# A change to a kernel

A Trainium2 kernel in raw Bass. Each change is traced through the code before it is run; then its result is given, and at the end why.

## The inputs

From the reference program:

~~~python
kernel_name = 'mk_seq_postln_d1_jaxref_r4_b829c3'
~~~

The reference program's inputs, by name, type and shape:

~~~text
L0_attn_x: float32 [8, 512, 256]
L0_attn_norm1_w: float32 [256]
L0_attn_norm1_b: float32 [256]
L0_attn_gate_w: float32 [256, 512]
L0_attn_gate_b: float32 [512]
L0_attn_state_w: float32 [256, 256]
L0_attn_state_b: float32 [256]
L0_attn_out_w: float32 [256, 256]
L0_attn_out_b: float32 [256]
L0_attn_norm2_w: float32 [256]
L0_attn_norm2_b: float32 [256]
L0_attn_mlp_w1: float32 [256, 1024]
L0_attn_mlp_b1: float32 [1024]
L0_attn_mlp_w2: float32 [1024, 256]
L0_attn_mlp_b2: float32 [256]
L0_ffn_ln_gamma: float32 [256]
L0_ffn_ln_beta: float32 [256]
L0_ffn_abel_w: float32 [256, 256]
L0_ffn_abel_b: float32 [256]
L0_ffn_moe_gate_w: float32 [256, 8]
L0_ffn_moe_gate_b: float32 [8]
L0_ffn_ew1: float32 [8, 256, 512]
L0_ffn_eb1: float32 [8, 512]
L0_ffn_ew2: float32 [8, 512, 256]
L0_ffn_eb2: float32 [8, 256]
L0_ffn_gens: float32 [3, 256, 256]
L0_ffn_gc_w: float32 [512, 1]
L0_ffn_gc_b: float32 [1]
~~~

## The kernel

This version passes the check below. Parts that the changes do not touch are left out, as marked.

~~~python
import concourse.bass as bass
from concourse import mybir
from contextlib import ExitStack
F32 = mybir.dt.float32
BF16 = mybir.dt.bfloat16
I32 = mybir.dt.int32
U32 = mybir.dt.uint32
ALU = mybir.AluOpType
ACT = mybir.ActivationFunctionType
AX = mybir.AxisListType
P = 128
BATCHES, TOKENS, D = 8, 512, 256
KC = D // P
TT = TOKENS // P
HID = 1024
HC = HID // P
EPS = 1e-5
NE, FE = 8, 512
FC = FE // P
NTILES = BATCHES * TT
SLOT = 256
ST = SLOT // P
QT = 2 * NTILES * P // SLOT + NE - 1
REGION = NTILES * P
HOME, FIRST, SECOND_W, MORE_W = D, D + 1, D + 2, D + 3
DG = D + 1
ROW = D + 8
TW = D + NE
NOWHERE = 1 << 20
def wait(eng, sem, value):
# ... lines 31 to 40 stand in the diff
    return last
GENS = 3
SQ_MAX = 20
R177 = 177.0 ** 0.5
C3 = 2.0 / 3.0
C1, C2 = C3 * (1 + R177) / 88, C3 * (1 + R177) / 352
C4 = (-271 + 29 * R177) / (315 * C3)
C5, C6 = 11 * (-1 + R177) / (1260 * C3), 11 * (-9 + R177) / (5040 * C3)
C7 = (89 - R177) / (5040 * C3 * C3)
CY2 = (857 - 58 * R177) / 630
def phase_a(nc, t, kept, scratch, added):
    (ident, gamma, beta, tef, tile_expert, tile_row, nowhere, turnmat) = [kept[n] for n in (
        "ident", "gamma", "beta", "tef", "tile_expert", "tile_row", "nowhere", "turnmat")]
    (words, w1_s, w2_s, ebias, eb1, gc_b, neg_half, eps_t) = [kept[n] for n in (
        "words", "w1_s", "w2_s", "ebias", "eb1", "gc_b", "neg_half", "eps_t")]
    ab_dram, abx_dram, zs_dram, eb_dram = scratch["abel"], scratch["abx"], scratch["zs"], scratch["eb"]
    ctx = ExitStack()
    with ctx:
        def sb(name, shape, dt=F32):
            return ctx.enter_context(nc.sbuf_tensor(name, shape, dt))
        def pb(name, shape, dt=F32):
            return ctx.enter_context(nc.psum_tensor(name, shape, dt))
        used = []
        def sem(name):
            used.append(ctx.enter_context(nc.semaphore(name)))
            return used[-1]
        taken = [0]
        def over_weights(n, dt=F32):
            at = taken[0]
            taken[0] += n
            return words[:, at:at + n].bitcast(dt) if dt != F32 else words[:, at:at + n]
        def tokens_of(x):
            return x.rearrange("p (t d) -> p t d", t=TT)
        def chunks_of(x):
            return x.rearrange("p (k n) -> p k n", k=KC)
        def split_of(x, k):
            return x.rearrange("p (s k n) -> p s k n", s=2, k=k)
        n1w, n1b = sb("n1w", [P, KC]), sb("n1b", [P, KC])
        n2w, n2b = sb("n2w", [P, KC]), sb("n2b", [P, KC])
        gate_b = sb("gate_b", [P, 2 * KC])
        state_b = sb("state_b", [P, KC])
        mlp_b1 = sb("mlp_b1", [P, HC])
        gc1_row = sb("gc1_row", [P, D])
        x1 = sb("x1", [P, TT, D])
        z2 = sb("z2", [P, TT, D])
        state_b_row = x1[:, 0]
        vectors = [(n1w, "n1w"), (n1b, "n1b"), (n2w, "n2w"), (n2b, "n2b"), (gate_b, "gate_b"),
                   (state_b, "state_b"), (mlp_b1, "mlp_b1"), (state_b_row, "state_b_row"), (gamma, "gamma"),
                   (beta, "beta"), (gc1_row, "gc1_row")]
        mean_w = sb("mean_w", [P, 2, KC, P], BF16)
        mlp_w1 = sb("mlp_w1", [P, 2, KC, HID], BF16)
        mlp_w2 = sb("mlp_w2", [P, 2, HC, D], BF16)
        z1 = tokens_of(over_weights(TT * D))
        xn = chunks_of(over_weights(KC * TOKENS))
        xn_s = split_of(over_weights(KC * TOKENS, BF16), KC)
        g, gg = [chunks_of(over_weights(KC * TOKENS)) for _ in range(2)]
        g_s, gg_s = [split_of(over_weights(KC * TOKENS, BF16), KC) for _ in range(2)]
        az, rz = [over_weights(TOKENS) for _ in range(2)]
        delta, decay = [over_weights(TOKENS) for _ in range(2)]
        u, q, y = [chunks_of(over_weights(KC * TOKENS)) for _ in range(3)]
        y_s = split_of(over_weights(KC * TOKENS, BF16), KC)
        gate_w = split_of(over_weights(KC * 2 * D, BF16), KC)
        state_w, out_w = [split_of(over_weights(KC * D, BF16), KC) for _ in range(2)]
        x_ob = tokens_of(over_weights(TT * D))
        weights = [(gate_w, "gate_w", KC, 2 * D), (state_w, "state_w", KC, D), (out_w, "out_w", KC, D),
                   (mlp_w1, "mlp_w1", KC, HID), (mlp_w2, "mlp_w2", HC, D)]
        staged = sb("staged", [P, 2, TT * DG + TT * D])
        mean_full = z2[:, 0].rearrange("p (k n) -> p k n", k=KC)
        mean_col = sb("mean_col", [P, KC])
        mean_b = sb("mean_b", [P, 1])
        tok_f = sb("tok_f", [P, KC, TW])
        tok_h = sb("tok_h", [P, KC, TW + NE], BF16)
        tok_l = sb("tok_l", [P, KC, TW], BF16)
        spare = [sb(f"raw{k}", [P, KC * FE])[:, :] for k in range(2)]
        tok_b = spare[0][0:1, 0:TW]
        tok_bl, bias2 = sb("tok_bl", [1, TW], BF16), sb("bias2", [2, TW + NE], BF16)
        tri, ones = sb("tri", [P, P], BF16), sb("ones", [P, P], BF16)
        ebase = sb("ebase", [P, NE], BF16)
        ones8 = sb("ones8", [P, NE])
        iota8i, iota8 = sb("iota8i", [P, NE], I32), sb("iota8", [P, NE])
# ... lines 121 to 129 left out
        xn2_s = sb("xn2_s", [P, 2, KC, TOKENS], BF16)
# ... lines 131 to 156 left out
        z4T_s = staged[:, 1, TT * DG:TT * DG + TT * D].bitcast(BF16).rearrange("p (k n) -> p k n", k=2 * KC)
# ... lines 158 to 178 left out
        bank = [pb(f"bank{k}", [P, 512]) for k in range(8)]
        def token_pair(k):
            return bank[k][:, :].rearrange("p (t d) -> p t d", t=2)
# ... lines 182 to 188 left out
        zT_done, xn_r, xn_head, xn_tail = [sem(n) for n in ("zT_done", "xn_r", "xn_head", "xn_tail")]
        gate_done, g_r, xg_r, g_head, g_tail, gg_head, gg_tail = [sem(n) for n in (
            "gate_done", "g_r", "xg_r", "g_head", "g_tail", "gg_head", "gg_tail")]
        zz_done, az_r, rz_r, ez_r, lz_r, delta_r, decay_r = [sem(n) for n in (
            "zz_done", "az_r", "rz_r", "ez_r", "lz_r", "delta_r", "decay_r")]
        u_done, b_done, u_r, q_r, y_r, y_head, y_tail = [sem(n) for n in (
            "u_done", "b_done", "u_r", "q_r", "y_r", "y_head", "y_tail")]
        out_done, x1_r = sem("out_done"), sem("x1_r")
# ... lines 197 to 199 left out
        z2T_done, xn2_r, xn2_head, xn2_tail = [sem(n) for n in ("z2T_done", "xn2_r", "xn2_head", "xn2_tail")]
        m_done, hf_r, h_head, h_tail, o_done, v_r = [sem(n) for n in (
            "m_done", "hf_r", "h_head", "h_tail", "o_done", "v_r")]
# ... lines 203 to 205 left out
        z4T_done, z4T_head, z4T_tail, ab_done, gelu_r, part_r, abx_r, abx_stored = [sem(n) for n in (
            "z4T_done", "z4T_head", "z4T_tail", "ab_done", "gelu_r", "part_r", "abx_r", "abx_stored")]
# ... lines 208 to 224 left out
        def fold_bank(m):
            return bank[(0, 1, 5, 4)[m % 4] if m < 4 * FC else (6, 7, 0, 1, 5, 4)[(m - 4 * FC) % 6]]
        def branch_bank(j, n):
            return bank[(2, 3, 6, 7)[n] if j == LAST else n]
        def turn_banks(j):
            return (6, 7) if j == LAST else (2, 3)
        def mat(k):
            return bank[k][:, :].rearrange("p (c d) -> p c d", c=KC)
        block = ctx.enter_context(nc.Block())
        @block.sync
        def _(sp):
# ... lines 236 to 238 left out
            def lay_biases(i, par):
                wait(sp, x1_r, 2 * i)
                sp.dma_start(x_ob[:, :, :], row4("out_b_row")).then_inc(ob_set, 16)
                wait(sp, v_r, 2 * (i - 1))
# ... lines 243 to 263 left out
            sp.dma_start(tok_f[:, :, D:TW], t["mgw"].rearrange("(k p) n -> p k n", p=P)).then_inc(tok_in, 16)
            sp.dma_start(tok_b[:, 0:D], t["abel_b"][0:1, :]).then_inc(tok_in, 16)
            sp.dma_start(tok_b[:, D:TW], t["mgb"][0:1, :]).then_inc(tok_in, 16)
# ... lines 267 to 288 left out
            for i in range(BATCHES):
# ... lines 290 to 303 left out
                if i == 0:
                    sp.wait_ge(bias_r, 3)
                    sp.dma_start(bias2[1:2, 0:TW], tok_bl[:, :]).then_inc(bias_set, 16)
# ... lines 307 to 409 left out
        def _(act):
# ... lines 411 to 420 left out
            def norm1(i):
                for c in range(KC):
                    act.wait_ge(zT_done, 2 * i + c + 1)
                    wait(act, xg_r, i)
                    wait(act, xn_tail, i)
                    nc.scalar.activation(xn[:, c], bank[6 + c if i == 0 else c][:, :], ACT.Identity,
# ... lines 427 to 444 left out
            def token_weights():
                act.wait_ge(tok_in, 64)
                for k in range(KC):
                    nc.scalar.activation(tok_h[:, k, 0:TW], tok_f[:, k], ACT.Copy, scale=gamma[:, k:k + 1])\
                        .then_inc(tok_head, 1)
            def silus(i, cs):
                for c in cs:
                    act.wait_ge(gate_done, 4 * i + c + 1)
                    wait(act, g_tail if c < KC else gg_tail, i)
                    dst = g if c < KC else gg
                    nc.scalar.activation(dst[:, c % KC], bank[c][:, :], ACT.Silu,
# ... lines 456 to 460 left out
            def norm2(j):
                for c in range(KC):
                    act.wait_ge(z2T_done, 2 * j + c + 1)
                    wait(act, xn2_tail, j)
                    nc.scalar.activation(xn2[:, c], bank[5 + c][:, :], ACT.Identity, bias=n2b[:, c:c + 1],
                                         scale=n2w[:, c:c + 1]).then_inc(xn2_r, 1)
            def magnitudes(i):
                act.wait_ge(zz_done, i + 1)
                wait(act, delta_r, i)
                nc.scalar.activation(az[:, :], bank[4][:, :], ACT.Abs, bias=mean_b[:, :]).then_inc(az_r, 1)
                nc.scalar.activation(rz[:, :], bank[4][:, :], ACT.Relu, bias=mean_b[:, :]).then_inc(rz_r, 1)
# ... lines 472 to 481 left out
            def gap_exps(j):
                act.wait_ge(gap_r, j + 1)
                at = slice(j * TT, (j + 1) * TT)
                nc.scalar.activation(td[:, at], td[:, at], ACT.Exp).then_inc(gap_exp, 1)
# ... lines 486 to 496 left out
            def gelus(j, ks):
                for k in ks:
                    act.wait_ge(m_done, HC * j + k + 1)
                    wait(act, h_tail, HC * j + k + 1 - HR)
                    nc.scalar.activation(hf[:, k % HR], bank[5 + (2 + k) % 3][:, :], ACT.Gelu,
# ... lines 502 to 504 left out
            def y_heads(i):
                for c in range(KC):
                    act.wait_ge(y_r, 2 * i + c + 1)
                    wait(act, out_done, 2 * i)
                    nc.scalar.activation(y_s[:, 0, c], y[:, c], ACT.Copy).then_inc(y_head, 1)
            def z4_heads(j):
                wait(act, ab_done, TT * j)
                for c in range(KC):
                    act.wait_ge(z4T_done, KC * j + c + 1)
                    nc.scalar.activation(z4T_s[:, c], bank[turn_banks(j)[c]][:, :], ACT.Copy).then_inc(z4T_head, 1)
            def branch_gelus(j):
# ... lines 516 to 518 left out
                for n in range(TT):
                    act.wait_ge(ab_done, TT * j + n + 1)
                    nc.scalar.activation(abel[j % 2][:, n, 0:D], branch_bank(j, n)[:, 0:D], ACT.Gelu).then_inc(gelu_r, 1)
# ... lines 522 to 567 left out
        def _(dve):
# ... lines 569 to 592 left out
            def stt(dst, x, c, z):
                return nc.vector.scalar_tensor_tensor(dst, x, c, z, ALU.mult, ALU.add)
# ... lines 595 to 600 left out
            def normalise(dst, src, mv, rs, done):
                for n in range(TT):
                    nc.vector.tensor_scalar(dst[:, n], src[:, n], mv[:, n, 0:1], rs[:, n:n + 1],
                                            ALU.subtract, ALU.mult).then_inc(done, 1)
            def split(dst, src, head, tail, b):
                nc.vector.tensor_copy(dst[:, 0], src).then_inc(head, 1)
                dve.wait_ge(head, b + 1)
                nc.vector.tensor_tensor(dst[:, 1], src, dst[:, 0], ALU.subtract).then_inc(tail, 1)
# ... lines 609 to 619 left out
            def norm1_split(i):
                dve.wait_ge(xn_r, 2 * i + 2)
                wait(dve, zz_done, i)
                split(xn_s, xn[:, :, :], xn_head, xn_tail, i)
# ... lines 624 to 701 left out
            def gate_column():
                dve.wait_ge(turnmat_r, 2)
                for k in range(KC):
                    at = turnmat[:, k, k * P:(k + 1) * P]
                    nc.vector.tensor_tensor(at, at, ident[:, :], ALU.add).then_inc(plus_one, 1)
# ... lines 707 to 712 left out
            def turned_biases():
                dve.wait_ge(eb_done, 1)
                nc.vector.tensor_copy(eb2[:, :], bank[4][0:NE, 0:DG]).then_inc(eb_r, 1)
            def w1_tails(es):
                for e in es:
                    at = slice(e * (KC * FE), (e + 1) * (KC * FE))
                    dve.wait_ge(w1_head, e + 1)
                    nc.vector.tensor_tensor(w1_s[:, 1, at], raw[e % RAW], w1_s[:, 0, at], ALU.subtract)\
                        .then_inc(w1_tail, 1)
            def w2_tails(es):
                for m in range(FC * es[0], FC * es[-1] + FC):
                    at = slice(m * DG, (m + 1) * DG)
                    dve.wait_ge(w2_head, m + 1)
                    nc.vector.tensor_tensor(w2_s[:, 1, at], fold_bank(m)[:, 0:DG], w2_s[:, 0, at], ALU.subtract)\
                        .then_inc(w2_tail, 1)
            def token_weights():
                for k in range(KC):
                    dve.wait_ge(tok_head, k + 1)
                    nc.vector.scalar_tensor_tensor(tok_l[:, k], tok_f[:, k], gamma[:, k:k + 1], tok_h[:, k, 0:TW],
                                                   ALU.mult, ALU.subtract).then_inc(tok_r, 1)
                dve.wait_ge(tok_r, KC)
                nc.vector.tensor_copy(tok_h[:, :, TW:TW + NE], tok_l[:, :, D:TW]).then_inc(tok_r, 1)
                dve.wait_ge(bias_done, 1)
                dve.wait_ge(const_r, 3)
                nc.vector.tensor_tensor(tok_b[:, :], tok_b[:, :], bank[5][0:1, 0:TW], ALU.add).then_inc(bias_r, 1)
                dve.wait_ge(bias_r, 1)
                nc.vector.tensor_copy(bias2[0:1, 0:TW], tok_b[:, :]).then_inc(bias_r, 1)
                dve.wait_ge(bias_r, 2)
                nc.vector.tensor_tensor(tok_bl[:, :], tok_b[:, :], bias2[0:1, 0:TW], ALU.subtract)\
# ... lines 742 to 747 left out
            def norm2(j):
                for h in range(2):
                    dve.wait_ge(out_done, 2 * j + h + 1)
                    dve.wait_ge(xob_r, 16 * j + 16)
                    wait(dve, xres_r, 16 * j)
                    nc.vector.tensor_tensor(x1[:, 2 * h:2 * h + 2], token_pair(2 + h), x_ob[:, 2 * h:2 * h + 2],
# ... lines 754 to 760 left out
            def norm2_split(j):
                dve.wait_ge(xn2_r, 2 * j + 2)
                wait(dve, m_done, HC * j)
                split(xn2_s, xn2[:, :, :], xn2_head, xn2_tail, j)
# ... lines 765 to 783 left out
            def scans(i, j):
                for c in range(KC):
                    dve.wait_ge(u_done, 2 * i + c + 1)
                    dve.wait_ge(delta_r, i + 1)
                    wait(dve, q_r, 2 * i)
                    nc.vector.scalar_tensor_tensor(u[:, c], bank[c][:, :], state_b[:, c:c + 1], delta[:, :],
                                                   ALU.add, ALU.mult).then_inc(u_r, 1)
                for c in range(KC):
# ... lines 792 to 794 left out
                    nc.vector.scalar_tensor_tensor(q[:, c], bank[2 + c][:, :], state_b[:, c:c + 1], u[:, c],
                                                   ALU.add, ALU.mult).then_inc(q_r, 1)
                for c in range(KC):
                    dve.wait_ge(q_r, 2 * i + c + 1)
# ... lines 799 to 804 left out
                for c in range(KC):
                    dve.wait_ge(y_head, 2 * i + c + 1)
                    nc.vector.tensor_tensor(y_s[:, 1, c], y[:, c], y_s[:, 0, c], ALU.subtract).then_inc(y_tail, 1)
            def branch_sum(j, par, h):
# ... lines 809 to 812 left out
                nc.vector.tensor_tensor(v[:, 2 * h:2 * h + 2], token_pair(6 + h), x_res[:, par, 2 * h:2 * h + 2],
                                        ALU.add).then_inc(v_r, 1)
            def norm3(j):
                dve.wait_ge(v_r, 2 * j + 2)
# ... lines 817 to 827 left out
            def z4_tails(j):
                for c in range(KC):
                    dve.wait_ge(z4T_head, KC * j + c + 1)
                    nc.vector.tensor_tensor(z4T_s[:, KC + c], bank[turn_banks(j)[c]][:, :], z4T_s[:, c], ALU.subtract)\
                        .then_inc(z4T_tail, 1)
            def logit_rows(j, beside=lambda n: None):
                for n in range(TT):
                    dve.wait_ge(gelu_r, TT * j + n + 1)
                    nc.vector.tensor_copy(logits[:, n], branch_bank(j, n)[:, D:TW]).then_inc(lg_r, 1)
                    beside(n)
                dve.wait_ge(lg_r, 2 * TT * j + TT)
                for n in range(TT):
                    nc.vector.tensor_tensor(logits[:, n], logits[:, n], branch_bank(j, n)[:, TW:TW + NE], ALU.add)\
# ... lines 841 to 874 left out
            def places(j):
                dve.wait_ge(rank_done, j + 1)
                link(nc.vector.tensor_tensor(
                    prod[:, :, :, :].rearrange("p r n e -> p r (n e)"),
                    bank[3 if j == LAST else 4][:, 0:TT * NE].rearrange("p (a m) -> p a m", a=1).to_broadcast([P, 2, TT * NE]),
# ... lines 880 to 889 left out
            def weigh(j):
                at = slice(j * TT, (j + 1) * TT)
# ... lines 892 to 894 left out
                link(nc.vector.tensor_scalar(wv[:, :], td[:, at], 1.0, None, ALU.add))
                link(nc.vector.reciprocal(wv[:, :], wv[:, :]))
                wait(dve, sent[j % 2], 16 * 2 * TT * (j // 2))
                nc.vector.tensor_tensor(tag(SECOND_W), td[:, at], wv[:, :], ALU.mult).then_inc(weight_r, 1)
# ... lines 899 to 982 left out
            gelu_tail(LAST, 0)
            gelu_tail(LAST, 1)
            w1_tails((3,))
            gelu_tail(LAST, 2)
            gelu_tail(LAST, 3)
            z4_tails(LAST - 1)
            w1_tails((4,))
            gelu_tail(LAST, 4)
            gelu_tail(LAST, 5)
            w1_tails((5,))
            gelu_tail(LAST, 6)
            gelu_tail(LAST, 7)
            logit_rows(LAST - 1)
            picked_of(LAST - 1)
            dots(LAST - 1)
            sums(LAST - 1)
            weigh(LAST - 1)
            places(LAST - 1)
            count_on(LAST - 1)
            w1_tails((6,))
            branch_sum(LAST, LAST % 2, 0)
            w1_tails((7,))
            branch_sum(LAST, LAST % 2, 1)
            norm3(LAST)
            w2_tails((0,))
            norm3_rows(LAST)
            w2_tails((1,))
            z4_tails(LAST)
            w2_tails((2,))
            logit_rows(LAST, dot_and_sum)
            picked_of(LAST)
            count_on(LAST)
            weigh(LAST)
            places(LAST)
            w2_tails((3, 4))
            def each_tile(x):
                return x.rearrange("p (a e) -> p a e", a=1).to_broadcast([P, QT, NE])
            def each_query(x):
                return x.rearrange("p (q a) -> p q a", a=1).to_broadcast([P, QT, NE])
            dve.wait_ge(cnt_done, 1)
            link(nc.vector.tensor_copy(cnt[:, :], bank[2][:, 0:NE]),
                 nc.vector.tensor_scalar(first_row[:, :], iota8[:, :], float(REGION), None, ALU.mult))
            link(nc.vector.tensor_tensor(
                over[:, :, :], cnt[:, :].rearrange("p (e a) -> p e a", a=1).to_broadcast([P, NE, 16]),
                iota16[:, :].rearrange("p (a m) -> p a m", a=1).to_broadcast([P, NE, 16]), ALU.is_gt),
                nc.vector.tensor_scalar(last_row[:, :], cnt[:, :], -float(SLOT), 0.0, ALU.add, ALU.max))
            link(nc.vector.reduce_sum(ntile[:, :], over[:, :, :], AX.X),
                 nc.vector.tensor_tensor(last_row[:, :], last_row[:, :], first_row[:, :], ALU.add))
            link(nc.vector.tensor_tensor_scan(cumt[:, :], ones8[:, :], ntile[:, :], 0.0, ALU.mult, ALU.add))
            link(nc.vector.tensor_tensor(base[:, :], cumt[:, :], ntile[:, :], ALU.subtract),
                 nc.vector.tensor_tensor(below[:, :, :], each_tile(cumt[:, :]), each_query(iotaq[:, :]), ALU.is_le))
            link(nc.vector.reduce_sum(tef[:, :], below[:, :, :], AX.X),
                 nc.vector.scalar_tensor_tensor(first_row[:, :], base[:, :], -float(SLOT), first_row[:, :],
                                                ALU.mult, ALU.add))
            link(nc.vector.tensor_scalar(tef[:, :], tef[:, :], float(NE - 1), None, ALU.min))
            w2_tails((5,))
            link(nc.vector.tensor_copy(tile_expert[:, :], tef[:, :]),
                 nc.vector.tensor_tensor(below[:, :, :], each_tile(iota8[:, :]), each_query(tef[:, :]), ALU.is_equal))
            link(nc.vector.tensor_tensor(tprod[:, 0], below[:, :, :], each_tile(first_row[:, :]), ALU.mult),
                 nc.vector.tensor_tensor(tprod[:, 1], below[:, :, :], each_tile(last_row[:, :]), ALU.mult))
            link(nc.vector.reduce_sum(rowf[:, :], tprod[:, 0], AX.X),
                 nc.vector.reduce_sum(limit[:, :], tprod[:, 1], AX.X))
            link(nc.vector.scalar_tensor_tensor(rowf[:, :], iotaq[:, :], float(SLOT), rowf[:, :], ALU.mult, ALU.add))
            link(nc.vector.tensor_tensor(tile_row[:, :], rowf[:, :], limit[:, :], ALU.min),
                 nc.vector.tensor_tensor(shift[:, :], rowf[:, :], limit[:, :], ALU.subtract))
            link(nc.vector.tensor_tensor(
                again[:, :, :], iotap[:, :].rearrange("p (a s) -> p a s", a=1).to_broadcast([P, QT, ST]),
                shift[:, :].rearrange("p (q a) -> p q a", a=1).to_broadcast([P, QT, ST]), ALU.is_lt))
            link(nc.vector.tensor_scalar(nowhere[:, :, :], again[:, :, :], float(NOWHERE), None, ALU.mult))
            w2_tails(range(6, NE))
        @block.tensor
        def _(pe):
            pe.wait_ge(ident_done, 3)
            def turn(src, banks, done):
                for c in range(KC):
                    for n in range(TT):
                        last = nc.tensor.transpose(bank[banks[c]][:, n * P:(n + 1) * P],
                                                   src[:, n, c * P:(c + 1) * P], ident[:, :])
                    last.then_inc(done, 1)
            def turn1(i):
# ... lines 1063 to 1070 stand in the diff
                    split_product(nc, bank[c][:, :], lambda s, k: gate_w[:, s, k, c * P:(c + 1) * P],
                                  lambda s, k: xn_s[:, s, k], KC).then_inc(gate_done, 1)
            def step_size(i):
                wait(pe, az_r, i)
                wait(pe, rz_r, i)
                wait(pe, pos_r, i - LAG)
                if i == 2:
                    pe.wait_ge(eb_r, 1)
                split_product(nc, bank[4][:, :], lambda s, k: mean_w[:, s, k], lambda s, k: xn_s[:, s, k], KC)\
                    .then_inc(zz_done, 1)
            def turn2(j):
                pe.wait_ge(z2_r, TT * j + TT)
                wait(pe, hf_r, HC * j)
                wait(pe, v_r, 2 * j - 1)
                if j == 0:
                    pe.wait_ge(bias_r, 1)
                turn(z2, (5, 6), z2T_done)
            def turn4(j, i):
                pe.wait_ge(z4_r, TT * j + TT)
                if i < BATCHES:
                    pe.wait_ge(g_r, 4 * i + 4)
                elif i == BATCHES:
                    pe.wait_ge(x1_r, 2 * LAST + 2)
                else:
# ... lines 1095 to 1107 stand in the diff
                wait(pe, gelu_r, TT * (i - LAG + 1))
                wait(pe, lg_r, 2 * TT * (i - LAG + 1))
                for c in range(KC):
                    split_product(nc, bank[c][:, :], lambda s, k: state_w[:, s, k, c * P:(c + 1) * P],
                                  lambda s, k: g_s[:, s, k], KC).then_inc(u_done, 1)
                pe.wait_ge(gg_tail, i + 1)
                for c in range(KC):
                    split_product(nc, bank[2 + c][:, :], lambda s, k: state_w[:, s, k, c * P:(c + 1) * P],
                                  lambda s, k: gg_s[:, s, k], KC).then_inc(b_done, 1)
            def mlp_down(j, halves):
                pe.wait_ge(h_tail, HC * j + HC)
                for h in halves:
                    for n in (2 * h, 2 * h + 1):
                        last = split_product(nc, token_pair(6 + h)[:, n % 2], lambda s, k: h_s[:, s, k, n * P:(n + 1) * P],
# ... lines 1122 to 1134 stand in the diff
                    last = nc.tensor.matmul(bank[5][0:1, 0:TW], beta[:, k:k + 1], tok_f[:, k], start=k == 0,
# ... lines 1136 to 1148 stand in the diff
                        pe.wait_ge(x1_r, 2 * LAST + n - KC + 1)
                    if i > BATCHES:
                        pe.wait_ge(gelu_r, TT * j)
                        pe.wait_ge(lg_r, 2 * TT * j)
                    if i >= BATCHES:
                        pe.wait_ge(u_r, 2 * LAST + 2)
                    out = branch_bank(j, n)
                    nc.tensor.matmul(out[:, 0:TW + NE], ones[0:2, :], bias2[:, :], start=True, stop=False)
# ... lines 1157 to 1165 stand in the diff
                pe.wait_ge(rz_r, min(j + LAG, LAST) + 1)
                wait(pe, pos_r, j)
                if j == 0:
                    pe.wait_ge(const_r, 4 + NE + 5)
                if j == LAST:
                    pe.wait_ge(gelu_r, TT * BATCHES)
                out = bank[3 if j == LAST else 4][:, 0:TT * NE].rearrange("p (n e) -> p n e", e=NE)
                nc.tensor.matmul(out, tri[:, :], picked[:, :, :], start=True, stop=False)
                nc.tensor.matmul(out, ones[:, :],
                                 ebase[:, :].rearrange("p (a e) -> p a e", a=1).to_broadcast([P, TT, NE]),
                                 start=False, stop=False)
                for n in range(TT - 1):
                    nc.tensor.matmul(out[:, n + 1:TT], ones[:, :], picked[:, n:n + 1, :].to_broadcast([P, TT - 1 - n, NE]),
                                     start=False, stop=False)
                nc.tensor.matmul(out, ones[:, :], seen[:, j % 2:j % 2 + 1, :].to_broadcast([P, TT, NE]),
                                 start=False, stop=True).then_inc(rank_done, 1)
            def turned_biases():
                pe.wait_ge(turn_r, KC)
                pe.wait_ge(az_r, 2)
                pe.wait_ge(rz_r, 2)
                for k in range(KC):
                    last = nc.tensor.matmul(bank[4][0:NE, 0:DG], eb2t[:, k], turnmat[:, k], start=k == 0,
                                            stop=k == KC - 1)
                last.then_inc(eb_done, 1)
            def fold(e):
                pe.wait_ge(raw_in[(NE + e) % RAW], 16 * ((NE + e) // RAW) + 16)
                w2t = raw[(NE + e) % RAW]
                for c in range(FC):
                    m = FC * e + c
                    if m < 2:
                        pe.wait_ge(gelu_r, TT * (LAST - 1) + m + 1)
                        pe.wait_ge(lg_r, 2 * TT * LAST)
                    elif m == 2:
                        pe.wait_ge(hf_r, HC * BATCHES)
                    elif m == 3:
                        pe.wait_ge(pos_r, LAST)
                    if m < 4 * FC:
                        wait(pe, w2_tail, m - 3)
                    elif m >= 4 * FC + 2:
                        pe.wait_ge(w2_tail, m - 5)
                    for k in range(KC):
                        last = nc.tensor.matmul(fold_bank(m)[:, 0:DG], w2t[:, k * FE + c * P:k * FE + (c + 1) * P],
                                                turnmat[:, k], start=k == 0, stop=k == KC - 1)
                    last.then_inc(fold_done, 1)
            def turn_mat(src, b, done):
                for m in range(KC):
                    for k in range(KC):
                        last = nc.tensor.transpose(mat(b)[:, k, m * P:(m + 1) * P], src[:, m, k * P:(k + 1) * P],
                                                   ident[:, :])
                last.then_inc(done, 1)
            def product(lhsT, rhs, b, done):
                for m in range(KC):
                    for k in range(KC):
                        last = nc.tensor.matmul(mat(b)[:, m], lhsT[:, k, m * P:(m + 1) * P], rhs[:, k],
                                                start=k == 0, stop=k == KC - 1)
                last.then_inc(done, 1)
            def exponential_round(n, lhs, rhs, paired=False):
                for s in range(GENS):
                    if isinstance(n, int) and n == 0:
                        pe.wait_ge(gens_in, 16)
                    else:
                        pe.wait_ge(mat_r, n - GENS + s + 1)
                    turn_mat(lhs[:, s], s, turned)
                for s in range(GENS):
                    pe.wait_ge(aT_r, n + s + 1)
                    if paired:
                        pe.wait_ge(rhs_r, n - GENS + s + 1)
                    product(aT[:, s], rhs[:, s], GENS + s, prod_done)
            def first_pair():
                turn_mat(X[:, 0], 6, pair_turned)
            def first_product():
                pe.wait_ge(pair_r, 1)
                product(aT[:, 0], X[:, 1], 7, pair_done)
            def second_pair():
                pe.wait_ge(turnmat_r, 1)
                turn_mat(L[:, 0], 6, pair_turned)
            def second_product():
                pe.wait_ge(pair_r, 2)
                product(aT[:, 1], X[:, 2], 7, pair_done)
            exponential_round(0, A, A)
            exponential_round(GENS, A2, U, True)
            exponential_round(2 * GENS, L, U, True)
            turn1(0)
            pe.wait_ge(sq_r, 6)
            squarings = pe.value_load(sq_i[0:1, 0:1], min_val=1, max_val=SQ_MAX)
            with pe.Fori(0, squarings) as k:
                exponential_round(k * GENS + 3 * GENS, X, X)
            pe.wait_ge(mat_r, squarings * GENS + 3 * GENS)
            for i in range(BATCHES):
# ... lines 1255 to 1261 stand in the diff
                    turn2(i - 1)
                gates(i, range(KC, 2 * KC))
                if i == 0:
                    pe.wait_ge(mean_done, 6)
                step_size(i)
                if i == 1:
                    pe.wait_ge(w_tail, len(weights))
                if i == 0:
                    first_pair()
                    token_bias()
                    first_product()
                    pe.wait_ge(w_tail, 2)
                else:
                    if j >= 0:
                        turn4(j, i)
                    mlp_up(i - 1, range(0, HC - 1))
                    if j >= 0:
                        branch(j, i)
                    mlp_up(i - 1, (HC - 1,))
                if i == 1:
                    turned_biases()
                states(i)
                if i > 0:
                    mlp_down(i - 1, (0,))
                if j >= 0:
                    ranks(j)
                if i == 0:
                    second_pair()
                if i < LAST:
                    turn1(i + 1)
                if i == 0:
                    second_product()
                    pe.wait_ge(w_tail, 3)
                project(i)
                if i > 0:
                    mlp_down(i - 1, (1,))
            turn2(LAST)
            mlp_up(LAST, range(0, 2))
            turn4(LAST - 1, BATCHES)
            mlp_up(LAST, range(2, HC))
            branch(LAST - 1, BATCHES)
            mlp_down(LAST, (0,))
            ranks(LAST - 1)
            mlp_down(LAST, (1,))
            fold(0)
            fold(1)
            turn4(LAST, BATCHES + 1)
            fold(2)
            branch(LAST, BATCHES + 1)
            fold(3)
            ranks(LAST)
            pe.wait_ge(seen_r, BATCHES)
            nc.tensor.matmul(bank[2][:, 0:NE], ones[:, :], seen[:, BATCHES % 2, :], start=True, stop=True)\
                .then_inc(cnt_done, 1)
            for e in range(4, NE):
                fold(e)
    numbers = sorted(s.num for s in used)
    nc.gpsimd.sem_clear(range(numbers[0], numbers[-1] + 1))
    nc.all_engine_barrier()
def moe(nc, t, scratch, added, out):
    keep = ExitStack()
    with keep:
        def ksb(name, shape, dt=F32):
            return keep.enter_context(nc.sbuf_tensor(name, shape, dt))
        ident = ksb("ident_b", [P, P])
        gamma, beta = ksb("gamma", [P, KC]), ksb("beta", [P, KC])
        tef = ksb("tef", [P, QT])
        tile_expert, tile_row = ksb("tile_expert", [P, QT], I32), ksb("tile_row", [P, QT], I32)
        nowhere = ksb("nowhere", [P, QT, ST])
        turnmat = ksb("turnmat", [P, KC, DG])
        words = ksb("words", [P, BATCHES * 2 * TT * DG])
        rows_of_experts = words[:, :].rearrange("p (b r t d) -> p b r t d", b=BATCHES, r=2, t=TT)
        W1 = NE * KC * FE
        w1_s = words[:, 0:W1].bitcast(BF16).rearrange("p (s n) -> p s n", s=2)
        w2_s = words[:, W1:W1 + NE * FC * DG].bitcast(BF16).rearrange("p (s n) -> p s n", s=2)
        ebias = ksb("ebias", [P, NE * DG])
        eb1 = ksb("eb1", [P, NE * FC])
        gc_b = ksb("gc_b", [P, 1])
        neg_half = ksb("neg_half", [P, 2 * TT])
        eps_t = ksb("eps_t", [P, TT])
# ... lines 1342 to 1345 left out
def experts(nc, kept, scratch, out):
# ... lines 1347 to 1353 left out
    with ctx:
# ... lines 1355 to 1366 left out
        is_first, more, at = sb("is_first", [P, 4, ST]), sb("more", [P, 4, ST]), sb("at_e", [P, 4, ST])
        weight = sb("weight", [P, 4, ST])
# ... lines 1369 to 1372 left out
        up_bank = [[pb(f"up{i}{j}", [P, 2, SLOT]) for j in range(2)] for i in range(2)]
# ... lines 1374 to 1386 left out
        total, less_mean = sb("total", [P, 2, TT]), sb("less_mean", [P, 2, TT])
# ... lines 1388 to 1401 left out
        def over_tiles(eng, body, first=0, last=QT, every_four=lambda q: None):
# ... lines 1403 to 1408 left out
            for q in range(TAIL, last):
# ... lines 1410 to 1460 left out
        def _(act):
# ... lines 1462 to 1470 left out
            def gelus(q, k):
                par = k % 2
                e = act.value_load(tile_expert[0:1, bass.ds(q, 1)], min_val=0, max_val=NE - 1)
                for c in range(FC):
# ... lines 1475 to 1477 left out
                    nc.scalar.activation(hf[:, par, c], up_bank[par][c // 2][:, c % 2], ACT.Gelu,
                                         bias=eb1[:, bass.ds(e * FC + c, 1)]).then_inc(hf_r, 1)
            def results(q, k):
                par = k % 2
                act.wait_ge(weight_r, q + 1)
                if not (isinstance(q, int) and q < 2):
                    before = (k - 2) % 4
                    act.wait_ge(ys_out[before], (q - 2 - before) * 4 * ST + 16 * ST)
                for n in range(ST):
                    act.wait_ge(yb_r, ST * q + n + 1)
                    nc.scalar.activation(ye[:, par, n], yb[:, par, n], ACT.Copy,
                                         scale=weight[:, k, n:n + 1]).then_inc(ye_r, 1)
# ... lines 1490 to 1526 left out
        def _(dve):
            def places(q, k):
# ... lines 1529 to 1537 left out
                nc.vector.scalar_tensor_tensor(at[:, k], is_first[:, k], -float(NTILES * P), tag(HOME, I32), ALU.mult,
                                               ALU.add).then_inc(at_r, 1)
                dve.wait_ge(more_r, q + 1)
                nc.vector.tensor_tensor(weight[:, k], more[:, k], tag(SECOND_W, F32), ALU.add)\
                    .then_inc(weight_r, 1)
                dve.wait_ge(at_r, q + 1)
                nc.vector.scalar_tensor_tensor(place[:, k], at[:, k], float(NTILES * P),
# ... lines 1545 to 1584 left out
            def mixed(b):
# ... lines 1586 to 1588 left out
                for n in range(TT):
                    nc.vector.scalar_tensor_tensor(mix[:, b % MIX, n], diff[:, b % 2, n, 0:D], gate[:, b, n:n + 1],
                                                   abx[:, b, n], ALU.mult, ALU.add,
                                                   accum_out=total[:, par, n:n + 1]).then_inc(mix_r, 1)
# ... lines 1593 to 1595 left out
                nc.vector.tensor_scalar(less_mean[:, par], total[:, par], -1.0 / D, None, ALU.mult).then_inc(mean_r, 1)
# ... lines 1597 to 1620 left out
        def _(pe):
            def turned_rows(q, k):
                pe.wait_ge(zs_in[k], (q - k) * 4 + 16)
                wait(pe, xe_r, KC * (q - 1))
                for s in range(ST):
                    for c in range(KC):
                        last = nc.tensor.transpose(turn_bank[k % 2][:, c, s * P:(s + 1) * P],
                                                   xr[:, k, s, c * P:(c + 1) * P], ident[:, :])
                last.then_inc(xT_done, 1)
            def up(q, r, e):
                par = r % 2
                pe.wait_ge(xe_tail, q + 1)
                for c in range(FC):
                    if c % 2 == 0:
                        wait(pe, hf_r, FC * (q - 2) + c + 2)
                    last = split_product(nc, up_bank[par][c // 2][:, c % 2],
                                         lambda s, k: w1_s[:, s, bass.ds(e * (KC * FE) + (k * FE + c * P), P)],
                                         lambda s, k: xe_s[:, par, s * KC + k], KC)
                    if c % 2:
                        last.then_inc(up_done, 1)
            def down(q, r, e):
                par = r % 2
                pe.wait_ge(h_tail, 2 * q + 2)
                for n in range(ST):
                    wait(pe, yb_r, ST * (q - 1) + n + 1)
                    last = split_product(nc, down_bank[n][:, 0:DG],
                                         lambda s, k: h_s[:, par, s, k, n * P:(n + 1) * P],
                                         lambda s, k: w2_s[:, s, bass.ds(e * (FC * DG) + k * DG, DG)], FC)
                last.then_inc(down_done, 1)
# ... lines 1650 to 1665 left out
def kernel(**inputs):
# ... lines 1667 to 1676 left out
    laid = {
# ... lines 1678 to 1682 left out
        "gate_w": a[L + "gate_w"], "state_w": a[L + "state_w"], "out_w": a[L + "out_w"],
        "mlp_w1": a[L + "mlp_w1"], "mlp_w2": a[L + "mlp_w2"],
# ... lines 1685 to 1706 left out
~~~

## The check

Each version is built for the chip and then run in the instruction-level simulator with its race detector on. The run must end, and the outputs must be finite and agree with the reference within bounds. A version can fail by a data race, a semaphore race, a deadlock, NaN or inf, wrong values, a read of memory that it has not written, or a refusal by the build. The simulator fills memory that was never written with NaN and refuses most reads of bytes that still belong to an earlier tile. The race detector takes semaphore waits and drains, with what follows from them, as order. Queue order serves between TensorE's matmuls and transposes, except in the row-tile case below; on another engine it does not order a compute instruction's write after an earlier compute instruction's read, whatever the distance. It also counts as data races, when nothing orders them, two engines on one PSUM bank and 32-partition quadrant, reads included; two matmuls from different row tiles of one tiling mode into one bank and quadrant; and two Pool instructions in which different Q7 cores both read or both write the same 16 partitions, the cores being counted from each operand's start partition. A wait on an engine's compute instruction covers its earlier compute instructions. Most reads of SBUF or PSUM bytes last written under another tensor's name are refused, padding included.

## Change 1, to the kernel above

~~~diff
--- before.py
+++ after.py
@@ -31,10 +31,12 @@
     if not isinstance(value, int) or value > 0:
         eng.wait_ge(sem, value)
 def split_product(nc, dst, lhs, rhs, terms, start=True, stop=True):
+    return part_product(nc, dst, lhs, rhs, terms, ((0, 0), (0, 1), (1, 0)), start, stop)
+def part_product(nc, dst, lhs, rhs, terms, parts, start, stop):
     n, last = 0, None
-    total = 3 * terms
+    total = len(parts) * terms
     for k in range(terms):
-        for a, b in ((0, 0), (0, 1), (1, 0)):
+        for a, b in parts:
             last = nc.tensor.matmul(dst, lhs(a, k), rhs(b, k), start=start and n == 0,
                                     stop=stop and n == total - 1)
             n += 1
@@ -1063,8 +1065,19 @@
                 pe.wait_ge(z1_r, TT * i + TT)
                 wait(pe, u_r, 2 * i)
                 turn(z1, (6, 7) if i == 0 else (0, 1), zT_done)
+            def first_gates(i):
+                def weight(c):
+                    return lambda s, k: gate_w[:, s, k, c * P:(c + 1) * P]
+                def rows_of_step(s, k):
+                    return xn_s[:, s, k]
+                pe.wait_ge(xn_head, i + 1)
+                for c in range(KC):
+                    part_product(nc, bank[c][:, :], weight(c), rows_of_step, KC, ((0, 0), (1, 0)), True, False)
+                pe.wait_ge(xn_tail, i + 1)
+                for c in range(KC):
+                    part_product(nc, bank[c][:, :], weight(c), rows_of_step, KC, ((0, 1),), False, True)\
+                        .then_inc(gate_done, 1)
             def gates(i, cs):
-                pe.wait_ge(xn_tail, i + 1)
                 for c in cs:
                     if c >= KC:
                         wait(pe, x1_r, 2 * (i - 1) + c - KC + 1)
@@ -1095,13 +1108,27 @@
                     pe.wait_ge(v_r, 2 * BATCHES)
                 turn(rows[:, j % 2], turn_banks(j), z4T_done)
             def mlp_up(j, ms):
-                pe.wait_ge(xn2_tail, j + 1)
-                wait(pe, v_r, 2 * j)
+                def up_bank(m):
+                    return bank[5 + (2 + m) % 3][:, :]
+                def weight(m):
+                    return lambda s, k: mlp_w1[:, s, k, m * P:(m + 1) * P]
+                def rows_of_step(s, k):
+                    return xn2_s[:, s, k]
+                if 0 in ms:
+                    pe.wait_ge(xn2_head, j + 1)
+                    wait(pe, v_r, 2 * j)
+                    for m in range(2):
+                        part_product(nc, up_bank(m), weight(m), rows_of_step, KC, ((0, 0), (1, 0)), True, False)
+                    pe.wait_ge(xn2_tail, j + 1)
+                    for m in range(2):
+                        part_product(nc, up_bank(m), weight(m), rows_of_step, KC, ((0, 1),), False, True)\
+                            .then_inc(m_done, 1)
                 for m in ms:
+                    if m < 2:
+                        continue
                     if m >= 3:
                         pe.wait_ge(hf_r, HC * j + m - 2)
-                    split_product(nc, bank[5 + (2 + m) % 3][:, :], lambda s, k: mlp_w1[:, s, k, m * P:(m + 1) * P],
-                                  lambda s, k: xn2_s[:, s, k], KC).then_inc(m_done, 1)
+                    split_product(nc, up_bank(m), weight(m), rows_of_step, KC).then_inc(m_done, 1)
             def states(i):
                 pe.wait_ge(g_tail, i + 1)
                 pe.wait_ge(g_r, 4 * i + 4)
@@ -1122,13 +1149,18 @@
                                              lambda s, k: mlp_w2[:, s, k], HC)
                     last.then_inc(o_done, 1)
             def project(i):
+                def weight(s, k):
+                    return out_w[:, s, k]
+                def tokens(n):
+                    return lambda s, k: y_s[:, s, k, n * P:(n + 1) * P]
+                pe.wait_ge(y_head, 2 * i + 2)
+                pe.wait_ge(q_r, 2 * i + 2)
+                for h in range(2):
+                    part_product(nc, token_pair(2 + h)[:, 0], tokens(2 * h), weight, KC, ((0, 0), (0, 1)), True, False)
                 pe.wait_ge(y_tail, 2 * i + 2)
                 for h in range(2):
-                    pe.wait_ge(q_r, 2 * i + h + 1)
-                    for n in (2 * h, 2 * h + 1):
-                        last = split_product(nc, token_pair(2 + h)[:, n % 2], lambda s, k: y_s[:, s, k, n * P:(n + 1) * P],
-                                             lambda s, k: out_w[:, s, k], KC)
-                    last.then_inc(out_done, 1)
+                    part_product(nc, token_pair(2 + h)[:, 0], tokens(2 * h), weight, KC, ((1, 0),), False, True)
+                    split_product(nc, token_pair(2 + h)[:, 1], tokens(2 * h + 1), weight, KC).then_inc(out_done, 1)
             def token_bias():
                 pe.wait_ge(tok_in, 64)
                 for k in range(KC):
@@ -1136,13 +1168,22 @@
                                             stop=k == KC - 1)
                 last.then_inc(bias_done, 1)
             def branch(j, i):
-                pe.wait_ge(z4T_tail, KC * (j + 1))
+                def of_tails(n):
+                    for k in range(KC):
+                        last = nc.tensor.matmul(branch_bank(j, n)[:, 0:TW + NE], z4T_s[:, KC + k, n * P:(n + 1) * P],
+                                                tok_h[:, k], start=False, stop=k == KC - 1)
+                    last.then_inc(ab_done, 1)
+                pe.wait_ge(z4T_head, KC * (j + 1))
                 if j == 0:
                     pe.wait_ge(tok_r, KC + 1)
                     pe.wait_ge(bias_r, 2)
                     pe.wait_ge(bias_set, 16)
                 for n in range(TT):
                     at = slice(n * P, (n + 1) * P)
+                    if n == KC:
+                        pe.wait_ge(z4T_tail, KC * (j + 1))
+                        for before in range(KC):
+                            of_tails(before)
                     if i < BATCHES:
                         pe.wait_ge(g_r, 4 * i + n + 1)
                     elif n >= KC:
@@ -1157,9 +1198,8 @@
                     for k in range(KC):
                         nc.tensor.matmul(out[:, 0:TW], z4T_s[:, k, at], tok_h[:, k, 0:TW], start=False, stop=False)
                         nc.tensor.matmul(out[:, 0:TW], z4T_s[:, k, at], tok_l[:, k], start=False, stop=False)
-                        last = nc.tensor.matmul(out[:, 0:TW + NE], z4T_s[:, KC + k, at], tok_h[:, k],
-                                                start=False, stop=k == KC - 1)
-                    last.then_inc(ab_done, 1)
+                    if n >= KC:
+                        of_tails(n)
             def ranks(j):
                 pe.wait_ge(picked_r, j + 1)
                 wait(pe, seen_r, j)
@@ -1255,7 +1295,7 @@
                 j = i - LAG
                 if i == 0:
                     pe.wait_ge(w_tail, 1)
-                gates(i, range(0, KC))
+                first_gates(i)
                 if i == 1:
                     pe.wait_ge(turnmat_r, 2)
                 if i > 0:
~~~

### Trace

**Step 1. The hunks in order.**
- `split_product` becomes a call to `part_product`, which has a `parts` tuple and `total = len(parts) * terms`.
- New `first_gates(i)`: banks 0 and 1, reading `xn_s`, `gate_w`; waits `xn_head` then `xn_tail`; increments `gate_done`. `gates` loses its `xn_tail` wait.
- `mlp_up`: m = 0, 1 are done in two passes on banks 7 and 5; waits `xn2_head`, `v_r`, then `xn2_tail`; increments `m_done`.
- `project`: banks 2 and 3; waits `y_head`, `q_r`, then `y_tail`; increments `out_done`.
- `branch`: waits `z4T_head`; the tail products for n = 0, 1 are delayed to n == 2; waits `z4T_tail` there; increments `ab_done`.
- The main loop calls `first_gates(i)` instead of `gates(i, range(0, KC))`.

**Step 2. `part_product`.** With three parts and terms = 2, total is 6, start at n = 0, stop at n = 5, as before. With `((0, 0), (1, 0))`, True, False: 4 matmuls, start on the first, no stop. With `((0, 1),)`, False, True: 2 matmuls, no start, stop at n = 1. Together they form the same six products. It returns `last`, so `.then_inc` has an instruction.

**Step 3. Which operand half each part reads.** In `first_gates`, a indexes `gate_w` and b indexes `xn_s`. Parts (0,0), (1,0) read `xn_s[:, 0]` only, and (0,1) reads `xn_s[:, 1]` after `xn_tail`. `mlp_up` has the same shape. In `project` the lhs is `tokens(...)`, thus `y_s`, so a is the y half: (0,0), (0,1) read `y_s[:, 0]` and (1,0) reads the tail after `y_tail`. No half is read before its wait.

**Step 4. Is bank 0 or 1 free at `xn_head`?** For i = 1, `norm1` on ACT reads `bank[c]`, incrementing `xn_r`. DVE's `norm1_split` waits `xn_r` 2i + 2 = 4 before the `tensor_copy` that increments `xn_head`. So `xn_head >= 2` implies both ACT reads ended. For i = 0 the norm reads banks 6 and 7, and banks 0, 1 were last used by `turn_mat` in the rounds; `pe.wait_ge(aT_r, n + s + 1)` is passed before each product. Nothing sits on DVE between head and tail except the head wait inside `split`, so the earlier wait loses only the tail instruction itself, which touches no PSUM.

**Step 5. Open groups in `first_gates`.** Bank 0 and bank 1 each hold one group. The Trainium skill's PSUM page states that a starting matmul clears bits over its own 2 KiB bank only, so bank 1's start leaves bank 0's bits set. The tail matmuls add. `gate_done` becomes 4i+1 after bank 0's stop; the matmuls that follow write bank 1, so the Silu on bank 0 meets no PE write. `silus` for c = 1 waits 4i+2.

**Step 6. The dropped wait in `gates`.** `gates(i, range(KC, 2 * KC))` and `step_size(i)` read both halves; both follow `first_gates(i)`, which passed `xn_tail` i+1 on the same queue. Overwrite of `xn_s` by the next split waits `zz_done` i, an increment on a matmul after every reader of the previous batch.

**Step 7. `mlp_up` calls.** Loop: `range(0, 7)`, then `(7,)`. Tail: `range(0, 2)`, then `range(2, 8)`. `0 in ms` holds for the first of each pair only, so m = 0, 1 run once; `continue` skips them later. `m_done` rises 8 per batch, in order of m. Banks: m = 0 → 7, m = 1 → 5, m = 2 → 6.
ACT `norm2` reads banks 5 and 6; `xn2_head` j+1 follows `xn2_r` 2j+2, so those reads ended. For j > 0 bank 7's former reader is `branch_sum`, covered by `wait(pe, v_r, 2 * j)`. At m_done = 8j+1 ACT reads bank 7 while PE finishes bank 5. m = 3 (bank 7) waits `hf_r` 8j+1. The Gelus of m = 6, 7 of the previous batch precede `h_tail`, awaited by `mlp_down`. `xn2_s` is rewritten only after `m_done` 8j.

**Step 8. `project`: does a start in one half of bank 2 destroy the other?** Order for h = 0: `[:, 0]` of bank 2 starts and stays open; bank 3's `[:, 0]` starts; after `y_tail`, bank 2's `[:, 0]` gets its two tail matmuls and closes; only then `split_product` starts `[:, 1]`. That clears bank 2's bits while no later matmul adds to `[:, 0]`. The data stay. Bank 3 is handled alike.

**Step 9. `project`: readers of banks 2, 3.** DVE's q reads `bank[2 + c]`; `pe.wait_ge(q_r, 2 * i + 2)` now covers both before any write, where formerly h = 0 waited for one. `y_head` 2i+2 implies `y_r` 2i+2, so the DVE work that made y is finished too. `out_done` 2i+1 comes after the last write to bank 2, and the remaining matmuls write bank 3, so `norm2` may read bank 2. `y_heads` rewrites after `out_done` 2i, and the DVE tail waits `y_head`.

**Step 10. `branch`, middle trip i < BATCHES.** `turn_banks(j)` = (2, 3); DVE `z4_tails` may still read banks 2, 3 when `z4T_head` is complete. Could PE write them? n = 0, 1 write banks 0, 1. At n == KC = 2, `pe.wait_ge(z4T_tail, KC * (j + 1))` comes before n = 2 writes bank 2. Banks 0, 1 are guarded by `g_r` 4i+n+1 (Silu reads), and their former logits by `lg_r` in `states(i-1)`.

**Step 11. `branch` at the end.** j = LAST-1, i = BATCHES: banks 0, 1 wait `u_r` 2·LAST+2 before the first matmul. j = LAST: turn banks are (6, 7), branch banks 2, 3, 6, 7. n = 0, 1 write 2, 3 after `gelu_r` TT·j and `lg_r` 2·TT·j; banks 6, 7 come at n = 2, 3, after `z4T_tail`. The tails of LAST-1 in banks 2, 3 were awaited in the preceding `branch`.

**Step 12. `branch` sums.** Each bank gets ones·bias2 with start, four head matmuls, then two tail matmuls with stop at k = 1. The start spans 0:272, so columns 264 to 272, which only the tail-side call with `tok_h` wide writes beyond the bias, already have bits set. The same products are summed, reordered. `ab_done` counts n = 0, 1, then 2, 3. `of_tails(0)` increments after the last write to bank 0. `z4_heads` rewrites after `ab_done` TT·j, which is the last `of_tails(3)`.

**Step 13. Cycles?** In `branch` the `g_r` waits for n = 0, 1 now precede the `z4T_tail` wait. PE formerly waited for all of these with no increment between them, so no engine needs PE progress that has vanished. `xn_head`, `xn2_head` and `y_head` are each produced before the matching tail, and the two tails inside `split` need only the head. `q_r` 2i+2 already precedes `y_head`. No cycle appears.

**Step 14. Weighing.** The users of these buffers in omitted lines see increments only after the same final reads as before. The riskiest new access is the branch write beside DVE's unfinished `z4_tails` reads in banks 2, 3 (or 6, 7); `pe.wait_ge(z4T_tail, KC * (j + 1))` at `n == KC` closes it. The interleaved `project` groups close before the second start. The forecast is that the version will pass.

Verdict before the run: it passes the check (chance of passing: 95 in 100).

### Result

The version passed the check. It also gave the right result on a Trainium2 chip.

## Why change 1 passed

A near version failed with a data race:

~~~text
PsumBankConflict: PSUM bank conflict (core 0): DVE READ(bank2) and the earlier PE WRITE(bank2) both use PSUM bank 2, partitions 0-31, and nothing orders them: the earlier instruction is PE instruction #623 and engine DVE is only synchronized with PE instructions through #590.
Prior Instruction I-4287 :  PE Matmult out=[dt.float32@bank2_set:[[512, 128], [1, 264]]] in=[dt.bfloat16@tok_l_set+264:[[528, 128], [1, 264]], dt.bfloat16@staged_set+6928:[[8208, 128], [1, 128]]] start_tensor_calc=False stop_tensor_calc=False tile_size=(128, 128) tile_position=(0, 0) 
[cut]
~~~

From that version to this one:

~~~diff
--- before.py
+++ after.py
@@ -1169,4 +1169,9 @@
                 last.then_inc(bias_done, 1)
             def branch(j, i):
+                def of_tails(n):
+                    for k in range(KC):
+                        last = nc.tensor.matmul(branch_bank(j, n)[:, 0:TW + NE], z4T_s[:, KC + k, n * P:(n + 1) * P],
+                                                tok_h[:, k], start=False, stop=k == KC - 1)
+                    last.then_inc(ab_done, 1)
                 pe.wait_ge(z4T_head, KC * (j + 1))
                 if j == 0:
@@ -1176,4 +1181,8 @@
                 for n in range(TT):
                     at = slice(n * P, (n + 1) * P)
+                    if n == KC:
+                        pe.wait_ge(z4T_tail, KC * (j + 1))
+                        for before in range(KC):
+                            of_tails(before)
                     if i < BATCHES:
                         pe.wait_ge(g_r, 4 * i + n + 1)
@@ -1190,12 +1199,6 @@
                         nc.tensor.matmul(out[:, 0:TW], z4T_s[:, k, at], tok_h[:, k, 0:TW], start=False, stop=False)
                         nc.tensor.matmul(out[:, 0:TW], z4T_s[:, k, at], tok_l[:, k], start=False, stop=False)
-                pe.wait_ge(z4T_tail, KC * (j + 1))
-                for n in range(TT):
-                    at = slice(n * P, (n + 1) * P)
-                    out = branch_bank(j, n)
-                    for k in range(KC):
-                        last = nc.tensor.matmul(out[:, 0:TW + NE], z4T_s[:, KC + k, at], tok_h[:, k],
-                                                start=False, stop=k == KC - 1)
-                    last.then_inc(ab_done, 1)
+                    if n >= KC:
+                        of_tails(n)
             def ranks(j):
                 pe.wait_ge(picked_r, j + 1)
~~~

The easiest place to break is `branch`, now entered on `z4T_head`. By then ACT has copied the turned rows, but DVE may still read `bank[turn_banks(j)[c]]` in `z4_tails`: banks 2 and 3 for j below LAST, banks 6 and 7 for LAST. `branch_bank(j, n)` first reaches those banks at n == 2. There `pe.wait_ge(z4T_tail, KC * (j + 1))` stands before the starting matmul. The trips n = 0 and 1 write banks 0 and 1, or 2 and 3 for LAST.

The near version had that wait after all four trips. Its message shows it: the PE write to bank 2 reads `tok_l_set+264` (k = 1) and `staged_set+6928`. `z4T_s` starts at 2 × (2052 + 1028) = 6160, and 6928 − 6160 = 768 = 512 + 256, so k = 1, n = 2. The DVE instruction is not named; it is likely the subtraction in `z4_tails`. The passing lines move the wait to `if n == KC` and issue `of_tails` for 0 and 1 there.

The deciding rule is the check's, and the Trainium skill's PSUM page says the same: two engines on one bank and 32-partition quadrant need an order, reads included. The page calls an overlap a hardware error.

In `project` two groups share a bank, but `[:, 0]` closes before `[:, 1]` starts, so clearing the bits costs no sum.

The trace in hindsight. The forecast was right. Step 10 decided it, with step 11 for the last batches; the near version's race confirms the hazard they closed. Step 13 is false: "PE formerly waited for all of these with no increment between them". The old loop ended n = 0 with `last.then_inc(ab_done, 1)` before it waited `g_r` 4i + 2 for n = 1, so one increment stood between. A cycle is ruled out instead by `pe.wait_ge(g_r, 4 * i + 4)` in `turn4`, which runs before `branch` when i < BATCHES; for i = BATCHES the trips 0 and 1 have no `x1_r` wait. Steps 7 and 13 lean on left-out lines for the order from `hf_r` to `h_tail` and from `q_r` to `y_r`; the pass raises no objection to either.

To carry over. When a consumer is released on the head copy instead of the tail, check whether its outputs go to the PSUM banks the tail subtraction still reads, and that the tail wait stands before the first such write, not merely before the tail operand is used.
